# A change to a kernel

A Trainium2 kernel in Tile for eight cores. Each change is traced through the code before it is run; then its result is given, and at the end why.

## The inputs

From the reference program:

~~~python
kernel_name = 'mk_seq_preln_d1_jaxref_r8_a25577'
_drawn_inputs = setup_float32
def setup_float32(seed: int=0):
    np.random.seed(seed)
    _w = jnp.asarray
    def _L0_attn_setup():
        import jax, jax.numpy as jnp
        import numpy as np
        import math
        D_MODEL = 256
        N_HEADS = 16
        D_HEAD = 128
        BATCH = 2
        SEQ = 256
        key = jax.random.key(0)
        ks = jax.random.split(key, 5)
        std = 0.02
        x = jax.random.normal(ks[0], (BATCH, SEQ, D_MODEL), dtype=jnp.float32)
        W_Q = std * jax.random.normal(ks[1], (N_HEADS, D_HEAD, D_MODEL), dtype=jnp.float32)
        W_K = std * jax.random.normal(ks[2], (N_HEADS, D_HEAD, D_MODEL), dtype=jnp.float32)
        W_V = std * jax.random.normal(ks[3], (N_HEADS, D_HEAD, D_MODEL), dtype=jnp.float32)
        W_O = std * jax.random.normal(ks[4], (N_HEADS, D_MODEL, D_HEAD), dtype=jnp.float32)
        return {'x': x, 'W_Q': W_Q, 'W_K': W_K, 'W_V': W_V, 'W_O': W_O}
    _L0_attn_in = _L0_attn_setup()
    def _L0_ffn_setup():
        import jax, jax.numpy as jnp
        import numpy as np
        LN_EPS = 1e-05
        Q_EPS = 1e-05
        def ternary_quantize(w):
            scale = jnp.mean(jnp.abs(w))
            return jnp.clip(jnp.round(w / (scale + Q_EPS)), -1.0, 1.0)
        def layernorm(x, gamma, beta):
            mu = jnp.mean(x, axis=-1, keepdims=True)
            var = jnp.mean(jnp.square(x - mu), axis=-1, keepdims=True)
            return (x - mu) * jax.lax.rsqrt(var + LN_EPS) * gamma + beta
        key = jax.random.key(0)
        k_x, k_w = jax.random.split(key)
        B, S, D_IN, D_OUT = (4, 256, 256, 256)
        x = jax.random.normal(k_x, (B, S, D_IN), dtype=jnp.float32)
        std = np.sqrt(2.0 / D_OUT).astype(np.float32)
        weight = jax.random.normal(k_w, (D_OUT, D_IN), dtype=jnp.float32) * std
        bias = jnp.zeros((D_OUT,), dtype=jnp.float32)
        ln_gamma = jnp.ones((D_IN,), dtype=jnp.float32)
        ln_beta = jnp.zeros((D_IN,), dtype=jnp.float32)
        return {'x': x, 'weight': weight, 'bias': bias, 'ln_gamma': ln_gamma, 'ln_beta': ln_beta}
    _L0_ffn_in = _L0_ffn_setup()
    _d = {'L0_attn_x': _L0_attn_in['x'], 'L0_attn_W_Q': _L0_attn_in['W_Q'], 'L0_attn_W_K': _L0_attn_in['W_K'], 'L0_attn_W_V': _L0_attn_in['W_V'], 'L0_attn_W_O': _L0_attn_in['W_O'], 'L0_ffn_weight': _L0_ffn_in['weight'], 'L0_ffn_bias': _L0_ffn_in['bias'], 'L0_ffn_ln_gamma': _L0_ffn_in['ln_gamma'], 'L0_ffn_ln_beta': _L0_ffn_in['ln_beta']}
    _x0 = _d['L0_attn_x']
    _d['L0_attn_x'] = jax.random.normal(jax.random.fold_in(jax.random.key(0), 1), (2, 1024, 256), dtype=_x0.dtype)
    del _x0
    return _d
def setup_float32(seed=0):
    import zlib
    import numpy as np
    out = dict(_drawn_inputs(seed))
    spreads = {'L0_ffn_bias': (0.0, 0.8), 'L0_ffn_ln_gamma': (1.0, 0.2), 'L0_ffn_ln_beta': (0.0, 0.1)}
    factors = {'L0_attn_W_Q': 8.0, 'L0_attn_W_K': 8.0}
    for name, (base, spread) in spreads.items():
        noise = np.random.default_rng([zlib.crc32(name.encode()), seed]).standard_normal(out[name].shape)
        drawn = base * np.exp(spread * noise) if base else spread * noise
        out[name] = jnp.asarray(drawn.astype(out[name].dtype))
    for name, factor in factors.items():
        out[name] = (out[name] * factor).astype(out[name].dtype)
    return out
def setup_inputs():
    return {k: jnp.asarray(v).astype(jnp.bfloat16) for k, v in setup_float32(0).items()}
~~~

## The kernel

This version passes the check below.

~~~python
import concourse.bass as bass
import concourse.tile as tile
from concourse import mybir
from concourse.masks import make_identity
ACT = mybir.ActivationFunctionType
ALU = mybir.AluOpType
AX = mybir.AxisListType
ET = mybir.EngineType
BF = mybir.dt.bfloat16
F32 = mybir.dt.float32
SCALE = 128.0 ** -0.5
GROUPS = [list(range(8))]
VS = 130
CLAMP = 60.0
SAFE = (2.0 ** -64, 2.0 ** 85)
CH = {
    "H": (512, 512, [(0,), (1,), (2,), (3,), (4,), (5, 7), (6,)]),
    "M": (256, 256, [(0, 1), (2, 3)]),
    "L": (0, 256, [(0, 1)]),
}
class Op:
    def __init__(self, name, engs, deps, prio, fn, acq=None, rel=None, lat=200, ready=0.0):
        self.name, self.engs, self.deps, self.prio, self.fn = name, engs, [d for d in deps if d], prio, fn
        self.acq, self.rel, self.lat, self.ready = acq, rel, lat, ready
        self.done = None
WEIGHT = {"D": 1.3}
class Plan:
    def __init__(self, slots):
        self.ops, self.free = [], dict(slots)
    def op(self, *a, **k):
        o = Op(*a, **k)
        self.ops.append(o)
        return o
    def run(self):
        todo = sorted(self.ops, key=lambda o: o.prio)
        busy, events, t = {}, [], 0.0
        while todo:
            started = True
            while started:
                started = False
                for o in todo:
                    if o.ready > t or any(d.done is None or d.done > t for d in o.deps):
                        continue
                    if o.acq and self.free[o.acq] == 0:
                        continue
                    _, dur, e = min((max(t, busy.get(e, 0.0)) + d * WEIGHT.get(e, 1.0), d, e) for e, d in o.engs.items())
                    if busy.get(e, 0.0) > t:
                        continue
                    busy[e] = t + dur
                    o.done = t + dur + o.lat
                    if o.acq:
                        self.free[o.acq] -= 1
                    if o.rel:
                        events.append((o.done, o.rel))
                    o.fn(e)
                    todo.remove(o)
                    started = True
                    break
            later = [v for v in busy.values() if v > t] + [v for v, _ in events if v > t]
            later += [o.ready for o in todo if o.ready > t]
            later += [o.done for o in self.ops if o.done is not None and o.done > t]
            assert later or not todo, [o.name for o in todo]
            if not later:
                break
            t = min(later)
            for ev in [v for v in events if v[0] <= t]:
                self.free[ev[1]] += 1
                events.remove(ev)
        return t
def input_shard_spec():
    return {}
def kernel(tc, ins, outs):
    nc = tc.nc
    out = outs[0]
    pid = nc.partition_id()
    with tc.sbuf_pool(name="keep", bufs=1) as kp:
        flag = kp.tile([1, 1], mybir.dt.int32, name="flag")
        attend(tc, ins, out, pid, flag)
        unsafe = nc.values_load(flag[0:1, 0:1], min_val=0, max_val=64)
    with tc.If(unsafe != 0, preferred_fallthrough_block=False):
        exact(tc, ins, out)
def attend(tc, ins, out, pid, flag):
    nc = tc.nc
    x = ins["L0_attn_x"]
    wq, wk, wv, wo = (ins["L0_attn_" + n] for n in ("W_Q", "W_K", "W_V", "W_O"))
    wf = ins["L0_ffn_weight"]
    b = pid % 2
    g = pid // 2
    with (
        tc.sbuf_pool(name="const", bufs=1) as cp,
        tc.sbuf_pool(name="work", bufs=2) as wp,
        tc.sbuf_pool(name="pt", bufs=40) as pp,
        tc.psum_pool(name="ps_s", bufs=3) as pss,
        tc.psum_pool(name="ps_z", bufs=2) as psz,
        tc.psum_pool(name="ps_m", bufs=3) as psm,
        tc.manual_schedule(engines={ET.PE, ET.Activation, ET.DVE, ET.Pool, ET.SP}),
    ):
        nc.scalar.preload_act_table_set("natural_log_exp_and_others")
        xs = cp.tile([128, 8, 256], BF, name="xs")
        xr = x[:, :, :].rearrange("b (t p) d -> p (b t) d", p=128)
        def load_x(eng, i):
            eng.dma_start(out=xs[:, 2 * i:2 * i + 2, :], in_=xr[:, bass.ds(b * 8 + 2 * i, 2), :])
        wn = {n: cp.tile([128, 4, 256], BF, name="wn_" + n) for n in "kqv"}
        won = cp.tile([128, 4, 2, 128], BF, name="won")
        def load_w(eng, n, w):
            eng.dma_start(out=wn[n][:], in_=w[bass.ds(g * 4, 4), :, :].rearrange("h e d -> e h d"))
        load_x(nc.sync, 0)
        load_x(nc.scalar, 1)
        load_w(nc.sync, "k", wk)
        load_x(nc.scalar, 2)
        load_x(nc.sync, 3)
        load_w(nc.scalar, "q", wq)
        load_w(nc.sync, "v", wv)
        nc.sync.dma_start(out=won[:], in_=wo[bass.ds(g * 4, 4), :, :].rearrange("h (m p) e -> p h m e", p=128))
        wfn = cp.tile([128, 2, 256], BF, name="wfn")
        nc.sync.dma_start(out=wfn[:], in_=wf[:, :].rearrange("(m p) i -> p m i", p=128))
        gam = cp.tile([128, 2], BF, name="gam")
        bet = cp.tile([128, 2], BF, name="bet")
        bia = cp.tile([1, 256], BF, name="bia")
        nc.sync.dma_start(out=gam[:], in_=ins["L0_ffn_ln_gamma"][:].rearrange("(m p) -> p m", p=128))
        nc.sync.dma_start(out=bet[:], in_=ins["L0_ffn_ln_beta"][:].rearrange("(m p) -> p m", p=128))
        nc.sync.dma_start(out=bia[:], in_=ins["L0_ffn_bias"][:].unsqueeze(0))
        xown = {}
        for c, (t0, n, _) in CH.items():
            T = n // 8
            xown[c] = cp.tile([2 * T, 256], BF, name="xown" + c)
            for bb in range(2):
                nc.sync.dma_start(out=xown[c][bb * T:(bb + 1) * T, :], in_=x[bb, bass.ds(pid * T + t0, T), :])
        dum = cp.tile([128, 512], BF, name="dum")
        nc.vector.memset(dum[:], 0.0)
        eps = cp.tile([128, 1], F32, name="eps")
        nc.vector.memset(eps[:], 1e-5)
        ident = cp.tile([128, 128], BF, name="ident")
        make_identity(nc, ident[:])
        ones = cp.tile([128, 128], BF, name="ones")
        nc.gpsimd.memset(ones[:], 1.0)
        ones32 = cp.tile([128, 128], F32, name="ones32")
        nc.gpsimd.memset(ones32[:], 1.0)
        va = cp.tile([128, 8, 4, VS], BF, name="va")
        nc.gpsimd.memset(va[:, :, :, 128:129], 1.0)
        wT = {n: cp.tile([128, 2, 4, 128], BF, name="wT_" + n) for n in "kqv"}
        woT = cp.tile([128, 4, 2, 128], BF, name="woT")
        xnT = cp.tile([128, 2, 1024], BF, name="xnT")
        kT = cp.tile([128, 4, 1024], BF, name="kT")
        qT = cp.tile([128, 4, 1024], BF, name="qT")
        zT = cp.tile([128, 4, 1024], BF, name="zT")
        xoT = {c: cp.tile([128, 2, CH[c][1] // 4], BF, name="xoT" + c) for c in CH}
        send = {c: cp.tile([128, 8, 2, CH[c][1] // 8], BF, name="send" + c) for c in CH}
        recv = {c: cp.tile([128, 2, 8, CH[c][1] // 8], BF, name="recv" + c) for c in CH}
        every = {c: cp.tile([CH[c][1] // 4, 8, 258], BF, name="every" + c) for c in CH}
        wqT = cp.tile([128, 2, 256], BF, name="wqT")
        wgT = cp.tile([128, 2, 256], BF, name="wgT")
        bias_bc = cp.tile([128, 256], F32, name="bias_bc")
        nws_bc = cp.tile([128, 256], F32, name="nws_bc")
        thr = cp.tile([128, 2], F32, name="thr")
        rall = cp.tile([128, 4, 8], F32, name="rall")
        recips = []
        plan = Plan({"mm": 3, "s": 3, "z": 2})
        T = {}
        def mm(shape, dt=F32):
            return psm.tile(shape, dt, name="mm", tag="mm")
        def copy(e, o, i):
            (nc.vector.tensor_copy if e == "D" else nc.scalar.copy)(o, i)
        PC = 0.53
        def pe(name, cols, deps, prio, fn, acq=None, ready=0.0, n=1):
            return plan.op(name, {"P": cols * PC + 20}, deps, prio, lambda e: fn(), acq=acq, ready=ready, lat=215)
        def evac(name, cols, deps, prio, fn, rel="mm", two=False, only=None):
            d = {"D": (cols / (2 if two else 1) + 64) / 0.96, "A": (cols + 62) / 1.2}
            return plan.op(name, {k: v for k, v in d.items() if only is None or k in only}, deps, prio, fn,
                           rel=rel, lat=165)
        def dve(name, dur, deps, prio, fn, **k):
            return plan.op(name, {"D": dur}, deps, prio, lambda e: fn(), lat=150, **k)
        def act(name, dur, deps, prio, fn, **k):
            return plan.op(name, {"A": dur}, deps, prio, lambda e: fn(), lat=175, **k)
        def pool(name, dur, deps, prio, fn, **k):
            return plan.op(name, {"O": dur}, deps, prio, lambda e: fn(), lat=k.pop("lat", 150), **k)
        def dummies():
            for _ in range(2):
                d = mm([128, 512])
                for _ in range(4):
                    nc.tensor.matmul(d[:], dum[:, 0:128], dum[:], start=True, stop=True)
        pe("dummies", 6400, [], 0, dummies)
        def w_transpose(n, prio, ready):
            def f():
                T["w", n] = mm([128, 8, 128], BF)
                for d in range(2):
                    for h in range(4):
                        nc.tensor.transpose(T["w", n][:, d * 4 + h, :], wn[n][:, h, d * 128:(d + 1) * 128], ident[:])
            o = pe("wt" + n, 1100, [], prio, f, acq="mm", ready=ready)
            return evac("wte" + n, 1024, [o], prio + 1,
                        lambda e: copy(e, wT[n][:].rearrange("p d h e -> p (d h) e"), T["w", n][:]), two=True)
        def wo_transpose(prio, ready):
            def f():
                T["wo"] = mm([128, 8, 128], BF)
                for h in range(4):
                    for m in range(2):
                        nc.tensor.transpose(T["wo"][:, h * 2 + m, :], won[:, h, m, :], ident[:])
            o = pe("wto", 1100, [], prio, f, acq="mm", ready=ready)
            return evac("wtoe", 1024, [o], prio + 1, lambda e: copy(
                e, woT[:].rearrange("p h m e -> p (h m) e"), T["wo"][:]), two=True)
        mv = cp.tile([128, 8, 2], F32, name="mv")
        rs = cp.tile([128, 8], F32, name="rs")
        nb = cp.tile([128, 8], F32, name="nb")
        def ln_pair(i, prio, ready, other):
            st = wp.tile([128, 2, 6], F32, name="st", bufs=4)
            xn = wp.tile([128, 2, 256], BF, name="xn", bufs=4)
            t = slice(2 * i, 2 * i + 2)
            def f_ag():
                for j in range(2):
                    nc.vector.bn_aggr(mv[:, 2 * i + j, :], st[:, j, :])
            def f_xn(e, j):
                k = 2 * i + j
                if e == "A":
                    nc.scalar.activation(xn[:, j, :], xs[:, k, :], ACT.Identity, bias=nb[:, k:k + 1], scale=rs[:, k:k + 1])
                else:
                    (nc.vector if e == "D" else nc.gpsimd).tensor_scalar(
                        xn[:, j, :], xs[:, k, :], mv[:, k, 0:1], rs[:, k:k + 1], ALU.subtract, ALU.mult)
            a = [dve(f"st{i}{j}", 335, [], prio, lambda j=j: nc.vector.bn_stats(st[:, j, :], xs[:, 2 * i + j, :]),
                     ready=ready) for j in range(2)]
            a = dve(f"ag{i}", 150, a, prio, f_ag)
            a = act(f"ln{i}", 188, [a], prio - 9, lambda: nc.scalar.activation(rs[:, t], mv[:, t, 1], ACT.Ln, bias=eps[:]))
            a = act(f"ex{i}", 95, [a], prio - 9, lambda: nc.scalar.activation(rs[:, t], rs[:, t], ACT.Exp, scale=-0.5))
            c = a
            if other == "A":
                c = dve(f"nb{i}", 70, [a], prio - 9, lambda: nc.vector.scalar_tensor_tensor(
                    nb[:, 2 * i:2 * i + 1], mv[:, 2 * i, 0:1], -1.0, rs[:, 2 * i:2 * i + 1], ALU.mult, ALU.mult))
            x0 = plan.op(f"xn{i}0", {"A": 493} if other == "A" else {"O": 900}, [c], prio - 8, lambda e: f_xn(e, 0), lat=170)
            x1 = plan.op(f"xn{i}1", {"D": 256}, [a], prio - 8, lambda e: f_xn(e, 1), lat=150)
            def f_t():
                T["x", i] = mm([128, 2, 2, 128], BF)
                for j in (1, 0):
                    for d in range(2):
                        nc.tensor.transpose(T["x", i][:, d, j, :], xn[:, j, d * 128:(d + 1) * 128], ident[:])
            o = pe(f"xt{i}", 600, [x0, x1], prio - 9, f_t, acq="mm")
            return evac(f"xte{i}", 512, [o], prio - 9, lambda e: copy(
                e, xnT[:, :, i * 256:(i + 1) * 256].rearrange("p d (j t) -> p d j t", j=2), T["x", i][:]), two=True)
        def proj(n, h, hf, deps, prio):
            dst = kT if n == "k" else qT
            def f():
                T[n, h, hf] = mm([128, 512])
                for d in range(2):
                    nc.tensor.matmul(T[n, h, hf][:], wT[n][:, d, h, :], xnT[:, d, hf * 512:(hf + 1) * 512],
                                     start=(d == 0), stop=(d == 1))
            o = pe(f"proj{n}{h}{hf}", 1024, deps, prio, f, acq="mm")
            return evac(f"proje{n}{h}{hf}", 512, [o], prio,
                        lambda e: copy(e, dst[:, h, hf * 512:(hf + 1) * 512], T[n, h, hf][:]))
        def vproj(t, deps, prio):
            def f():
                T["v", t] = mm([128, 4, 128])
                for d in range(2):
                    nc.tensor.matmul(T["v", t][:].rearrange("p h e -> p (h e)"), xnT[:, d, t * 128:(t + 1) * 128],
                                     wT["v"][:, d, :, :].rearrange("p h e -> p (h e)"),
                                     start=(d == 0), stop=(d == 1))
            o = pe(f"v{t}", 1024, deps, prio, f, acq="mm")
            return evac(f"ve{t}", 512, [o], prio, lambda e: copy(e, va[:, t, :, 0:128], T["v", t][:]))
        loc, pdone = {}, {}
        def scores(h, c, i, deps, prio):
            t0, nq, groups = CH[c]
            ms = groups[i]
            cols, col, diag = [], 0, []
            for m in ms:
                q0 = max(t0, m * 128)
                cols.append((m, col, q0, t0 + nq - q0))
                if m * 128 >= t0:
                    diag.append(col)
                col += t0 + nq - q0
            def f():
                s = T["s", h, c, i] = pss.tile([128, 512], F32, name="s")
                p = T["p", h, c, i] = pp.tile([128, 768], BF, name="p")
                for m, co, q0, n in cols:
                    loc[h, c, m] = (p, co, q0)
                    nc.tensor.matmul(s[:, co:co + n], kT[:, h, m * 128:(m + 1) * 128],
                                     qT[:, h, q0:q0 + n], start=True, stop=True)
            sc = wp.tile([128, 512], F32, name="sc", bufs=6)
            def f_c():
                nc.vector.tensor_scalar(sc[:, 0:col], T["s", h, c, i][:, 0:col], CLAMP / SCALE, -CLAMP / SCALE,
                                        ALU.min, ALU.max)
            def f_e():
                nc.scalar.activation(T["p", h, c, i][:, 0:col], sc[:, 0:col], ACT.Exp, scale=SCALE)
            def f_m():
                p = T["p", h, c, i]
                k = len(diag)
                st = diag[1] - diag[0] if k > 1 else 128
                ap = p[:, diag[0]:diag[0] + k * st].rearrange("p (k n) -> p k n", k=k)[:, :, 0:128]
                nc.gpsimd.affine_select(ap, ap, pattern=[[0, k], [1, 128]], compare_op=ALU.is_ge,
                                        fill=0.0, base=0, channel_multiplier=-1)
            o = pe(f"s{h}{c}{i}", col, deps, prio, f, acq="s")
            o = plan.op(f"c{h}{c}{i}", {"D": (col + 64) / 0.96}, [o], prio, lambda e: f_c(), rel="s", lat=165)
            o = plan.op(f"e{h}{c}{i}", {"A": (col + 62) / 1.2}, [o], prio, lambda e: f_e(), lat=175)
            if diag:
                o = pool(f"m{h}{c}{i}", 350 if len(diag) > 1 else 245, [o], prio, f_m)
            for m in ms:
                pdone[h, c, m] = o
        def pv(h, c, jj, deps, prio):
            j0 = CH[c][0] // 128 + jj * 2
            def f():
                zp = T["z", h, c, jj] = psz.tile([128, 2, 256], F32, name="zp")
                for k in range(2):
                    j = j0 + k
                    for m in range(j + 1):
                        p, col, q0 = loc[h, c, m]
                        o = col + j * 128 - q0
                        nc.tensor.matmul(zp[:, k, 0:129], p[:, o:o + 128], va[:, m, h, 0:129],
                                         start=(m == 0), stop=(m == j))
            r = rall[:, h, j0:j0 + 2]
            z = wp.tile([128, 2, 128], BF, name="z", bufs=16)
            def f_z(e):
                zp = T["z", h, c, jj]
                if e == "D":
                    nc.vector.tensor_tensor(z[:], zp[:, :, 0:128], r.unsqueeze(2).to_broadcast([128, 2, 128]),
                                            ALU.mult)
                else:
                    for k in range(2):
                        nc.scalar.activation(z[:, k, :], zp[:, k, 0:128], ACT.Copy, scale=rall[:, h, j0 + k:j0 + k + 1])
            def f_t():
                pt = T["zt", h, c, jj] = mm([128, 256], BF)
                for k in range(2):
                    nc.tensor.transpose(pt[:, k * 128:(k + 1) * 128], z[:, k, :], ident[:])
            ms = range(j0 + 2)
            o = pe(f"pv{h}{c}{jj}", 131 * (2 * j0 + 3), deps + [pdone[h, c, m] for m in ms], prio, f, acq="z")
            rc = dve(f"rc{h}{c}{jj}", 77, [o], prio, lambda: nc.vector.reciprocal(r, T["z", h, c, jj][:, :, 128]))
            o = plan.op(f"zn{h}{c}{jj}", {"D": 335, "A": 520}, [rc], prio, f_z, rel="z", lat=170)
            o = pe(f"zt{h}{c}{jj}", 256, [o], prio - 1, f_t, acq="mm")
            t0 = CH[c][0] + jj * 256
            recips.append(rc)
            return evac(f"zte{h}{c}{jj}", 256, [o], prio - 1,
                        lambda e: copy(e, zT[:, h, t0:t0 + 256], T["zt", h, c, jj][:]), two=True)
        def oproj(c, m, zdeps, prio):
            t0, n, _ = CH[c]
            def part(hs):
                def f():
                    if hs[0] == 0:
                        T["o", c, m] = mm([128, 8, n // 8])
                    for h in hs:
                        nc.tensor.matmul(T["o", c, m][:].rearrange("p s t -> p (s t)"), woT[:, h, m, :],
                                         zT[:, h, t0:t0 + n], start=(h == 0), stop=(h == 3))
                return f
            groups = [(0, 1, 2, 3)] if c == "H" else [(0, 1, 2), (3,)]
            o = None
            for gr in groups:
                o = pe(f"o{c}{m}{gr[0]}", n * len(gr), [o] + [d for h in gr for d in zdeps[h]], prio, part(gr),
                       acq="mm" if gr[0] == 0 else None)
            return evac(f"oe{c}{m}", n, [o], prio, lambda e: copy(e, send[c][:, :, m, :], T["o", c, m][:]))
        def ffn_prep(prio, ready):
            wab = wp.tile([128, 1], F32, name="wab", bufs=1)
            up = wp.tile([128, 512], BF, name="up", bufs=1)
            dn = wp.tile([128, 512], BF, name="dn", bufs=1)
            gamf = wp.tile([128, 2], F32, name="gamf", bufs=1)
            betb = wp.tile([128, 2, 128], BF, name="betb", bufs=1)
            a = dve("wab", 602, [], prio, lambda: nc.vector.tensor_reduce(
                wab[:], wfn[:].rearrange("p m i -> p (m i)"), AX.X, ALU.add, apply_absolute_value=True), ready=ready)
            def f1():
                T["f1"] = mm([128, 1])
                nc.tensor.matmul(T["f1"][:], ones32[:], wab[:], start=True, stop=True)
            a = pe("f1", 200, [a], prio, f1, acq="mm")
            def thr_():
                nc.vector.tensor_scalar(thr[:, 0:1], T["f1"][:], 0.5 / 65536, 0.5e-5, ALU.mult, ALU.add)
                nc.vector.tensor_scalar(thr[:, 1:2], T["f1"][:], -0.5 / 65536, -0.5e-5, ALU.mult, ALU.add)
            a = dve("thr", 140, [a], prio, thr_, rel="mm")
            def f2():
                T["f2"] = mm([128, 2, 2, 128], BF)
                for i in range(2):
                    for m in range(2):
                        nc.tensor.transpose(T["f2"][:, i, m, :], wfn[:, m, i * 128:(i + 1) * 128], ident[:])
            t = pe("f2", 600, [a], prio, f2, acq="mm")
            def tern():
                pf = T["f2"][:].rearrange("p i m o -> p (i m o)")
                nc.vector.tensor_scalar(up[:], pf, thr[:, 0:1], None, ALU.is_gt)
                nc.vector.tensor_scalar(dn[:], pf, thr[:, 1:2], None, ALU.is_lt)
            a = dve("tern", 800, [t], prio, tern, rel="mm")
            a = pool("wqT", 1217, [a], prio, lambda: nc.gpsimd.tensor_tensor(
                wqT[:].rearrange("p i o -> p (i o)"), up[:], dn[:], ALU.subtract))
            k = pool("gamf", 125, [], prio, lambda: nc.gpsimd.tensor_copy(gamf[:], gam[:]), ready=ready + 500)
            w = [pool(f"wg{i}", 894, [a, k], prio, lambda i=i: nc.gpsimd.tensor_scalar(
                wgT[:, i, :], wqT[:, i, :], gamf[:, i:i + 1], None, ALU.mult)) for i in range(2)]
            k = pool("betb", 340, [], prio, lambda: nc.gpsimd.tensor_copy(
                betb[:], bet[:].unsqueeze(2).to_broadcast([128, 2, 128])), ready=ready + 1000)
            def f3():
                psb = T["f3"] = mm([128, 2, 256])
                for i in range(2):
                    nc.tensor.matmul(psb[:, 0, :], betb[:, i, :], wqT[:, i, :], start=(i == 0), stop=False)
                nc.tensor.matmul(psb[:, 0, :], ones[0:1, :], bia[:], start=False, stop=True)
                for i in range(2):
                    nc.tensor.matmul(psb[:, 1, :], ones[:], wgT[:, i, :], start=(i == 0), stop=(i == 1))
            a = pe("f3", 1500, [k] + w, prio, f3, acq="mm")
            a1 = dve("bias", 330, [a], prio, lambda: nc.vector.tensor_copy(bias_bc[:], T["f3"][:, 0, :]))
            a2 = dve("nws", 330, [a, a1], prio, lambda: nc.vector.tensor_scalar(
                nws_bc[:], T["f3"][:, 1, :], -1.0, None, ALU.mult), rel="mm")
            return [a1, a2] + w
        def xown_transpose(c, prio, ready):
            n = CH[c][1] // 4
            def f():
                T["xo", c] = mm([128, 2, n], BF)
                for m in range(2):
                    nc.tensor.transpose(T["xo", c][:, m, :], xown[c][:, m * 128:(m + 1) * 128], ident[0:n, 0:n])
            o = pe("xo" + c, 2 * n + 250, [], prio, f, acq="mm", ready=ready)
            return evac("xoe" + c, 2 * n, [o], prio, lambda e: copy(e, xoT[c][:], T["xo", c][:]), two=True)
        def exchange1(c, deps, prio):
            def f():
                with tc.collective(replica_groups=GROUPS, shared_outs=[recv[c][:]], sems=1, stream="a" + c) as cc:
                    (s,) = cc.sems
                    inc = cc.remote_dma_broadcast_einops(recv[c][:], send[c][:], remote_sem=s,
                                                         rearrange="R P S m t -> S P m R t")
                    cc.wait_inc(s, inc, acquire=[recv[c][:]])
            return pool("x1" + c, 100, deps, prio, f, lat=2500)
        def row_flags(y, n, prio):
            ext = wp.tile([128, 2], F32, name="ext", bufs=1)
            bad = wp.tile([128, 2], F32, name="badrow", bufs=1)
            def f_a():
                rr = rall[:].rearrange("p h j -> p (h j)")
                nc.vector.tensor_reduce(ext[:, 0:1], rr, AX.X, ALU.max)
                nc.vector.tensor_reduce(ext[:, 1:2], rr, AX.X, ALU.min)
            def f_b():
                nc.vector.tensor_scalar(bad[:, 0:1], ext[:, 0:1], 1.0 / SAFE[0], None, ALU.is_gt)
                nc.vector.tensor_scalar(bad[:, 1:2], ext[:, 1:2], 1.0 / SAFE[1], None, ALU.is_lt)
            def f_p():
                T["rf"] = mm([n, 2])
                nc.tensor.matmul(T["rf"][:], ones32[:, 0:n], bad[:], start=True, stop=True)
            a = dve("ext", 200, recips, prio + 2, f_a)
            a = dve("badrow", 150, [a], prio + 2, f_b)
            a = pe("rf", 100, [a], prio + 2, f_p, acq="mm")
            return dve("rfe", 80, [a], prio + 2, lambda: nc.vector.tensor_scalar(
                y[:, 256:258], T["rf"][:], 1.0, None, ALU.min), rel="mm")
        def f_bad():
            T["bad"] = mm([1, 16])
            nc.tensor.matmul(T["bad"][:], ones[0:64, 0:1], every["L"][:, :, 256:258], start=True, stop=True)
        def tail(c, deps, prio):
            n = CH[c][1] // 4
            rv = recv[c][:].rearrange("p m (g b) t -> p g m (b t)", b=2)
            slots = [xoT[c][:]] + [rv[:, gg] for gg in range(4)]
            def f_px():
                px = T["px", c] = psz.tile([n, 2, 128], F32, name="zp")
                for m in range(2):
                    for k, sl in enumerate(slots):
                        nc.tensor.matmul(px[:, m, :], sl[:, m], ident[:], start=(k == 0), stop=(k == 4))
            def f_py():
                py = T["py", c] = mm([n, 256])
                for m in range(2):
                    for k, sl in enumerate(slots):
                        nc.tensor.matmul(py[:], sl[:, m], wgT[:, m, :], start=(m + k == 0), stop=(m == 1 and k == 4))
            st = wp.tile([n, 6], F32, name="st2" + c)
            mv = wp.tile([n, 2], F32, name="mv2" + c)
            rs = wp.tile([n, 1], F32, name="rs2" + c)
            rb = wp.tile([n, 256], F32, name="rb" + c)
            t = wp.tile([n, 256], F32, name="t" + c)
            y = wp.tile([n, 258], BF, name="y" + c)
            flat = lambda: T["px", c][:].rearrange("p m o -> p (m o)")
            a = pe("px" + c, 1400, deps, prio, f_px, acq="z")
            k = pe("py" + c, 2600, deps, prio + 1, f_py, acq="mm")
            s1 = dve("bn" + c, 335, [a], prio, lambda: nc.vector.bn_stats(st[:], flat()))
            s2 = dve("ba" + c, 75, [s1], prio, lambda: nc.vector.bn_aggr(mv[:], st[:]))
            l1 = act("ln" + c, 188, [s2], prio, lambda: nc.scalar.activation(
                rs[:], mv[:, 1:2], ACT.Ln, bias=eps[0:n, :]))
            l2 = act("ex" + c, 95, [l1], prio, lambda: nc.scalar.activation(rs[:], rs[:], ACT.Exp, scale=-0.5))
            d = dve("rb" + c, 335, [a], prio + 1, lambda: nc.vector.tensor_tensor(
                rb[:], flat(), bias_bc[0:n, :], ALU.add), rel="z")
            e = dve("t" + c, 395, [k, s2], prio, lambda: nc.vector.scalar_tensor_tensor(
                t[:], nws_bc[0:n, :], mv[:, 0:1], T["py", c][:], ALU.mult, ALU.add), rel="mm")
            f = dve("y" + c, 395, [e, d, l2], prio, lambda: nc.vector.scalar_tensor_tensor(
                y[:, 0:256], t[:], rs[:], rb[:], ALU.mult, ALU.add))
            m = row_flags(y, n, prio) if c == "L" else pool("y0" + c, 100, [], prio, lambda: nc.gpsimd.memset(y[:, 256:258], 0.0))
            def f_x():
                t0, nn, _ = CH[c]
                tt = nn // 8
                with tc.collective(replica_groups=GROUPS, shared_outs=[every[c][:]], sems=1, stream="g" + c) as cc:
                    (s,) = cc.sems
                    inc = cc.remote_dma_broadcast_einops(every[c][:], y[:], remote_sem=s, repeat="R p f -> S p R f")
                    cc.wait_inc(s, inc, acquire=[every[c][:]])
            o = pool("x2" + c, 100, [f, m], prio, f_x, lat=2800)
            def f_s(bb):
                t0, nn, _ = CH[c]
                tt = nn // 8
                eng = nc.sync if bb == 0 or c != "L" else nc.scalar
                eng.dma_start(out=out[bb, t0:t0 + nn, :].rearrange("(s t) f -> t s f", t=tt),
                              in_=every[c][bb * tt:(bb + 1) * tt, :, 0:256])
            if c == "L":
                checks.append(pe("bad", 60, [o], prio, f_bad, acq="mm"))
            for bb in range(2):
                plan.op(f"st{c}{bb}", {"A" if bb and c == "L" else "SP": 400}, [o], prio, lambda e, bb=bb: f_s(bb))
        R0 = 3600.0
        kx = [ln_pair(i, 10 + i, (3550, 4000, 5250, 5650)[i], "AAOO"[i]) for i in range(4)]
        wk_e = w_transpose("k", 14, 4900)
        wq_e = w_transpose("q", 30, 6450)
        wv_e = w_transpose("v", 31, 7250)
        K = {(0, 0): proj("k", 0, 0, [wk_e] + kx[:2], 32)}
        K[0, 1] = proj("k", 0, 1, [wk_e] + kx[2:], 33)
        Q = {(0, 1): proj("q", 0, 1, [wq_e] + kx[2:], 34)}
        kdep = lambda h, c, i: [Q[h, 1 if c == "H" else 0]] + [K[h, hf] for hf in {m // 4 for m in CH[c][2][i]}]
        ve = [vproj(t, [wv_e, kx[t // 2]], 140 + t) for t in range(8)]
        wo_e = wo_transpose(360, 15000)
        Z = {}
        for h in range(4):
            base = 100 * (h + 1)
            for i in range(7):
                scores(h, "H", i, kdep(h, "H", i), base + i)
            if h < 3:
                for hf in range(2):
                    K[h + 1, hf] = proj("k", h + 1, hf, [wk_e] + kx[2 * hf:2 * hf + 2], base + 30 + hf)
                Q[h + 1, 1] = proj("q", h + 1, 1, [wq_e] + kx[2:], base + 32)
            for jj in range(2):
                Z[h, "H", jj] = pv(h, "H", jj, ve[:6 + 2 * jj], base + 50 + 2 * jj)
            Q[h, 0] = proj("q", h, 0, [wq_e] + kx[:2], base + 60)
        fp = ffn_prep(290, 16000)
        xo = {c: xown_transpose(c, 390, 18000) for c in CH}
        for h in range(4):
            for c, base in (("M", 500), ("L", 600)):
                for i in range(len(CH[c][2])):
                    scores(h, c, i, kdep(h, c, i), base + 10 * h + i)
                Z[h, c, 0] = pv(h, c, 0, ve[:4 if c == "M" else 2], base + 10 * h + 5)
        checks = []
        for c, prio in (("H", 470), ("M", 570), ("L", 670)):
            zd = {h: [Z[h, c, jj] for jj in range(2 if c == "H" else 1)] for h in range(4)}
            oe = [oproj(c, m, zd, prio + m) for m in range(2)]
            xe = exchange1(c, oe, prio)
            tail(c, [xe, xo[c]] + fp, prio + 110 if c != "L" else prio)
        dve("flag", 80, checks, 700, lambda: nc.vector.tensor_reduce(flag[:], T["bad"][:], AX.X, ALU.max))
        plan.run()
def exact(tc, ins, out):
    nc = tc.nc
    x = ins["L0_attn_x"]
    with (
        tc.sbuf_pool(name="xc", bufs=1) as cp,
        tc.sbuf_pool(name="xw", bufs=2) as wp,
        tc.psum_pool(name="xps", bufs=2) as pss,
        tc.psum_pool(name="xpt", bufs=2) as pst,
        tc.psum_pool(name="xpm", bufs=2) as psm,
    ):
        ident = cp.tile([128, 128], BF, name="xident")
        make_identity(nc, ident[:])
        eps = cp.tile([128, 1], F32, name="xeps")
        nc.vector.memset(eps[:], 1e-5)
        ones = cp.tile([128, 128], F32, name="xones")
        nc.vector.memset(ones[:], 1.0)
        one = cp.tile([1, 128], BF, name="xone")
        nc.vector.memset(one[:], 1.0)
        acc = cp.tile([128, 16, 256], F32, name="xacc")
        xnT = cp.tile([128, 2, 2048], BF, name="xxnT")
        def normalise(src, dst):
            st = wp.tile([128, 6], F32, name="xst")
            mv = wp.tile([128, 2], F32, name="xmv")
            rs = wp.tile([128, 1], F32, name="xrs")
            nc.vector.bn_stats(st[:], src)
            nc.vector.bn_aggr(mv[:], st[:])
            nc.scalar.activation(rs[:], mv[:, 1:2], ACT.Ln, bias=eps[:])
            nc.scalar.activation(rs[:], rs[:], ACT.Exp, scale=-0.5)
            nc.vector.tensor_scalar(dst, src, mv[:, 0:1], rs[:], ALU.subtract, ALU.mult)
        def transposed(dst, srcs):
            pt = pst.tile([128, len(srcs), 128], BF, name="xpt")
            for k, sc in enumerate(srcs):
                nc.tensor.transpose(pt[:, k, :], sc, ident[:])
            nc.vector.tensor_copy(dst, pt[:])
        xs = cp.tile([128, 16, 256], BF, name="xxs")
        nc.sync.dma_start(out=xs[:], in_=x[:, :, :].rearrange("b (t p) d -> p (b t) d", p=128))
        for t in range(16):
            nc.vector.tensor_copy(acc[:, t, :], xs[:, t, :])
            xn = wp.tile([128, 2, 128], BF, name="xxn")
            normalise(xs[:, t, :], xn[:].rearrange("p a c -> p (a c)"))
            transposed(xnT[:, :, t * 128:(t + 1) * 128], [xn[:, 0, :], xn[:, 1, :]])
        with tc.For_i(0, 16) as h:
            w = wp.tile([128, 3, 256], BF, name="xwq")
            for i, n in enumerate("KQV"):
                nc.sync.dma_start(out=w[:, i:i + 1, :],
                                  in_=ins["L0_attn_W_" + n][bass.ds(h, 1), :, :].rearrange("h e d -> e h d"))
            wo = wp.tile([128, 2, 128], BF, name="xwo")
            nc.sync.dma_start(out=wo[:], in_=ins["L0_attn_W_O"][bass.ds(h, 1), :, :].rearrange(
                "h (m p) e -> p (h m) e", p=128))
            wT = wp.tile([128, 3, 2, 128], BF, name="xwT")
            for i in range(3):
                transposed(wT[:, i], [w[:, i, 0:128], w[:, i, 128:256]])
            woT = wp.tile([128, 2, 128], BF, name="xwoT")
            transposed(woT[:], [wo[:, 0, :], wo[:, 1, :]])
            for b in range(2):
                kq = wp.tile([128, 2, 1024], BF, name="xkq")
                for i in range(2):
                    for f in range(2):
                        pm = psm.tile([128, 512], F32, name="xpm")
                        for d in range(2):
                            c0 = b * 1024 + f * 512
                            nc.tensor.matmul(pm[:], wT[:, i, d, :], xnT[:, d, c0:c0 + 512], start=(d == 0), stop=(d == 1))
                        nc.vector.tensor_copy(kq[:, i, f * 512:(f + 1) * 512], pm[:])
                v = wp.tile([128, 8, 128], BF, name="xv")
                for t in range(8):
                    pm = psm.tile([128, 512], F32, name="xpm")
                    for d in range(2):
                        c0 = b * 1024 + t * 128
                        nc.tensor.matmul(pm[:, 0:128], xnT[:, d, c0:c0 + 128], wT[:, 2, d, :], start=(d == 0), stop=(d == 1))
                    nc.vector.tensor_copy(v[:, t, :], pm[:, 0:128])
                for j in range(8):
                    n = (j + 1) * 128
                    ps = pss.tile([128, 1024], F32, name="xs")
                    for c0 in range(0, n, 512):
                        c1 = min(n, c0 + 512)
                        nc.tensor.matmul(ps[:, c0:c1], kq[:, 1, j * 128:n], kq[:, 0, c0:c1], start=True, stop=True)
                    s = wp.tile([128, 1024], F32, name="xsm")
                    nc.vector.tensor_scalar(s[:, 0:n], ps[:, 0:n], SCALE, None, ALU.mult)
                    nc.gpsimd.affine_select(s[:, n - 128:n], s[:, n - 128:n], pattern=[[-1, 128]], compare_op=ALU.is_ge,
                                            fill=-1e9, base=0, channel_multiplier=1)
                    mx = wp.tile([128, 1], F32, name="xmx")
                    nc.vector.tensor_reduce(mx[:], s[:, 0:n], AX.X, ALU.max)
                    nc.vector.tensor_scalar(mx[:], mx[:], -1.0, None, ALU.mult)
                    p = wp.tile([128, 1024], BF, name="xp")
                    l = wp.tile([128, 1], F32, name="xl")
                    nc.scalar.activation(p[:, 0:n], s[:, 0:n], ACT.Exp, bias=mx[:], accum_out=l[:])
                    nc.vector.reciprocal(l[:], l[:])
                    pT = wp.tile([128, 8, 128], BF, name="xpT")
                    transposed(pT[:, 0:j + 1], [p[:, m * 128:(m + 1) * 128] for m in range(j + 1)])
                    pm = psm.tile([128, 512], F32, name="xpm")
                    for m in range(j + 1):
                        nc.tensor.matmul(pm[:, 0:128], pT[:, m, :], v[:, m, :], start=(m == 0), stop=(m == j))
                    z = wp.tile([128, 128], BF, name="xz")
                    nc.vector.tensor_scalar(z[:], pm[:, 0:128], l[:], None, ALU.mult)
                    zT = wp.tile([128, 1, 128], BF, name="xzT")
                    transposed(zT[:], [z[:]])
                    pm = psm.tile([128, 512], F32, name="xpm")
                    nc.tensor.matmul(pm[:, 0:256], zT[:, 0, :], woT[:].rearrange("p m e -> p (m e)"), start=True, stop=True)
                    nc.vector.tensor_tensor(acc[:, b * 8 + j, :], acc[:, b * 8 + j, :], pm[:, 0:256], ALU.add)
        wfn = wp.tile([128, 2, 256], BF, name="xwfn")
        nc.sync.dma_start(out=wfn[:], in_=ins["L0_ffn_weight"][:, :].rearrange("(m p) i -> p m i", p=128))
        gam = wp.tile([128, 2], BF, name="xgam")
        bet = wp.tile([128, 2], BF, name="xbet")
        gamf = wp.tile([128, 2], F32, name="xgamf")
        betf = wp.tile([128, 2], F32, name="xbetf")
        bia = wp.tile([1, 256], BF, name="xbia")
        nc.sync.dma_start(out=gam[:], in_=ins["L0_ffn_ln_gamma"][:].rearrange("(m p) -> p m", p=128))
        nc.sync.dma_start(out=bet[:], in_=ins["L0_ffn_ln_beta"][:].rearrange("(m p) -> p m", p=128))
        nc.sync.dma_start(out=bia[:], in_=ins["L0_ffn_bias"][:].unsqueeze(0))
        nc.vector.tensor_copy(gamf[:], gam[:])
        nc.vector.tensor_copy(betf[:], bet[:])
        wab = wp.tile([128, 1], F32, name="xwab")
        nc.vector.tensor_reduce(wab[:], wfn[:].rearrange("p m i -> p (m i)"), AX.X, ALU.add, apply_absolute_value=True)
        pm = psm.tile([128, 512], F32, name="xpm")
        nc.tensor.matmul(pm[:, 0:1], ones[:], wab[:], start=True, stop=True)
        thr = wp.tile([128, 2], F32, name="xthr")
        nc.vector.tensor_scalar(thr[:, 0:1], pm[:, 0:1], 0.5 / 65536, 0.5e-5, ALU.mult, ALU.add)
        nc.vector.tensor_scalar(thr[:, 1:2], pm[:, 0:1], -0.5 / 65536, -0.5e-5, ALU.mult, ALU.add)
        up = wp.tile([128, 2, 256], BF, name="xup")
        dn = wp.tile([128, 2, 256], BF, name="xdn")
        nc.vector.tensor_scalar(up[:], wfn[:], thr[:, 0:1], None, ALU.is_gt)
        nc.vector.tensor_scalar(dn[:], wfn[:], thr[:, 1:2], None, ALU.is_lt)
        nc.vector.tensor_tensor(up[:], up[:], dn[:], ALU.subtract)
        wqT = wp.tile([128, 2, 2, 128], BF, name="xwqT")
        for i in range(2):
            transposed(wqT[:, i], [up[:, m, i * 128:(i + 1) * 128] for m in range(2)])
        for t in range(16):
            xn = wp.tile([128, 2, 128], BF, name="xxn")
            normalise(acc[:, t, :], xn[:].rearrange("p a c -> p (a c)"))
            pt = pst.tile([128, 2, 128], BF, name="xpt")
            yT = wp.tile([128, 2, 128], BF, name="xyT")
            for i in range(2):
                nc.tensor.transpose(pt[:, i, :], xn[:, i, :], ident[:])
                nc.vector.tensor_scalar(yT[:, i, :], pt[:, i, :], gamf[:, i:i + 1], betf[:, i:i + 1], ALU.mult, ALU.add)
            pm = psm.tile([128, 512], F32, name="xpm")
            for i in range(2):
                nc.tensor.matmul(pm[:, 0:256], yT[:, i, :], wqT[:, i].rearrange("p m o -> p (m o)"),
                                 start=(i == 0), stop=False)
            nc.tensor.matmul(pm[:, 0:256], one[:], bia[:], start=False, stop=True)
            y = wp.tile([128, 256], BF, name="xy")
            nc.vector.tensor_tensor(y[:], acc[:, t, :], pm[:, 0:256], ALU.add)
            nc.sync.dma_start(out=out[t // 8, (t % 8) * 128:(t % 8 + 1) * 128, :], in_=y[:])
~~~

## The check

Each version is built for the chip and then run in the instruction-level simulator with its race detector on. The run must end, and the outputs must be finite and agree with the reference within bounds. A version can fail by a data race, a semaphore race, a deadlock, NaN or inf, wrong values, a read of memory that it has not written, or a refusal by the build. The simulator fills memory that was never written with NaN and refuses most reads of bytes that still belong to an earlier tile. Tile gives a tile its slot at its first write; tiles of one tag take their slots in the order in which the code first writes them, while other ready work may be reordered; a deadlock over slots is found when the kernel is built.

## Change 1, to the kernel above

~~~diff
--- before.py
+++ after.py
@@ -155,7 +155,7 @@
         thr = cp.tile([128, 2], F32, name="thr")
         rall = cp.tile([128, 4, 8], F32, name="rall")
         recips = []
-        plan = Plan({"mm": 3, "s": 3, "z": 2})
+        plan = Plan({"mm": 3, "s": 3, "z": 2, "sc": 6})
         T = {}
         def mm(shape, dt=F32):
             return psm.tile(shape, dt, name="mm", tag="mm")
@@ -179,6 +179,10 @@
                 d = mm([128, 512])
                 for _ in range(4):
                     nc.tensor.matmul(d[:], dum[:, 0:128], dum[:], start=True, stop=True)
+        def warm():
+            d = psz.tile([128, 512], F32, name="zp")
+            for _ in range(9):
+                nc.tensor.matmul(d[:], dum[:, 0:128], dum[:], start=True, stop=True)
         pe("dummies", 6400, [], 0, dummies)
         def w_transpose(n, prio, ready):
             def f():
@@ -242,7 +246,7 @@
                     nc.tensor.matmul(T[n, h, hf][:], wT[n][:, d, h, :], xnT[:, d, hf * 512:(hf + 1) * 512],
                                      start=(d == 0), stop=(d == 1))
             o = pe(f"proj{n}{h}{hf}", 1024, deps, prio, f, acq="mm")
-            return evac(f"proje{n}{h}{hf}", 512, [o], prio,
+            return evac(f"proje{n}{h}{hf}", 512, [o], min(prio, 35 + h),
                         lambda e: copy(e, dst[:, h, hf * 512:(hf + 1) * 512], T[n, h, hf][:]))
         def vproj(t, deps, prio):
             def f():
@@ -252,7 +256,7 @@
                                      wT["v"][:, d, :, :].rearrange("p h e -> p (h e)"),
                                      start=(d == 0), stop=(d == 1))
             o = pe(f"v{t}", 1024, deps, prio, f, acq="mm")
-            return evac(f"ve{t}", 512, [o], prio, lambda e: copy(e, va[:, t, :, 0:128], T["v", t][:]))
+            return evac(f"ve{t}", 512, [o], 50, lambda e: copy(e, va[:, t, :, 0:128], T["v", t][:]))
         loc, pdone = {}, {}
         def scores(h, c, i, deps, prio):
             t0, nq, groups = CH[c]
@@ -271,12 +275,12 @@
                     loc[h, c, m] = (p, co, q0)
                     nc.tensor.matmul(s[:, co:co + n], kT[:, h, m * 128:(m + 1) * 128],
                                      qT[:, h, q0:q0 + n], start=True, stop=True)
-            sc = wp.tile([128, 512], F32, name="sc", bufs=6)
             def f_c():
+                sc = T["sc", h, c, i] = wp.tile([128, 512], F32, name="sc", bufs=6)
                 nc.vector.tensor_scalar(sc[:, 0:col], T["s", h, c, i][:, 0:col], CLAMP / SCALE, -CLAMP / SCALE,
                                         ALU.min, ALU.max)
             def f_e():
-                nc.scalar.activation(T["p", h, c, i][:, 0:col], sc[:, 0:col], ACT.Exp, scale=SCALE)
+                nc.scalar.activation(T["p", h, c, i][:, 0:col], T["sc", h, c, i][:, 0:col], ACT.Exp, scale=SCALE)
             def f_m():
                 p = T["p", h, c, i]
                 k = len(diag)
@@ -285,8 +289,8 @@
                 nc.gpsimd.affine_select(ap, ap, pattern=[[0, k], [1, 128]], compare_op=ALU.is_ge,
                                         fill=0.0, base=0, channel_multiplier=-1)
             o = pe(f"s{h}{c}{i}", col, deps, prio, f, acq="s")
-            o = plan.op(f"c{h}{c}{i}", {"D": (col + 64) / 0.96}, [o], prio, lambda e: f_c(), rel="s", lat=165)
-            o = plan.op(f"e{h}{c}{i}", {"A": (col + 62) / 1.2}, [o], prio, lambda e: f_e(), lat=175)
+            o = plan.op(f"c{h}{c}{i}", {"D": (col + 64) / 0.96}, [o], prio, lambda e: f_c(), acq="sc", rel="s", lat=165)
+            o = plan.op(f"e{h}{c}{i}", {"A": (col + 62) / 1.2}, [o], prio, lambda e: f_e(), rel="sc", lat=175)
             if diag:
                 o = pool(f"m{h}{c}{i}", 350 if len(diag) > 1 else 245, [o], prio, f_m)
             for m in ms:
@@ -318,12 +322,12 @@
                     nc.tensor.transpose(pt[:, k * 128:(k + 1) * 128], z[:, k, :], ident[:])
             ms = range(j0 + 2)
             o = pe(f"pv{h}{c}{jj}", 131 * (2 * j0 + 3), deps + [pdone[h, c, m] for m in ms], prio, f, acq="z")
-            rc = dve(f"rc{h}{c}{jj}", 77, [o], prio, lambda: nc.vector.reciprocal(r, T["z", h, c, jj][:, :, 128]))
-            o = plan.op(f"zn{h}{c}{jj}", {"D": 335, "A": 520}, [rc], prio, f_z, rel="z", lat=170)
-            o = pe(f"zt{h}{c}{jj}", 256, [o], prio - 1, f_t, acq="mm")
+            rc = dve(f"rc{h}{c}{jj}", 77, [o], 51, lambda: nc.vector.reciprocal(r, T["z", h, c, jj][:, :, 128]))
+            o = plan.op(f"zn{h}{c}{jj}", {"D": 335, "A": 520}, [rc], 51, f_z, rel="z", lat=170)
+            o = pe(f"zt{h}{c}{jj}", 256, [o], 52, f_t, acq="mm")
             t0 = CH[c][0] + jj * 256
             recips.append(rc)
-            return evac(f"zte{h}{c}{jj}", 256, [o], prio - 1,
+            return evac(f"zte{h}{c}{jj}", 256, [o], 52,
                         lambda e: copy(e, zT[:, h, t0:t0 + 256], T["zt", h, c, jj][:]), two=True)
         def oproj(c, m, zdeps, prio):
             t0, n, _ = CH[c]
@@ -340,7 +344,7 @@
             for gr in groups:
                 o = pe(f"o{c}{m}{gr[0]}", n * len(gr), [o] + [d for h in gr for d in zdeps[h]], prio, part(gr),
                        acq="mm" if gr[0] == 0 else None)
-            return evac(f"oe{c}{m}", n, [o], prio, lambda e: copy(e, send[c][:, :, m, :], T["o", c, m][:]))
+            return evac(f"oe{c}{m}", n, [o], 53, lambda e: copy(e, send[c][:, :, m, :], T["o", c, m][:]))
         def ffn_prep(prio, ready):
             wab = wp.tile([128, 1], F32, name="wab", bufs=1)
             up = wp.tile([128, 512], BF, name="up", bufs=1)
@@ -428,16 +432,27 @@
             n = CH[c][1] // 4
             rv = recv[c][:].rearrange("p m (g b) t -> p g m (b t)", b=2)
             slots = [xoT[c][:]] + [rv[:, gg] for gg in range(4)]
+            if c != "L":
+                part = [wp.tile([128, 2, n], F32, name=f"part{k}" + c, bufs=1) for k in range(3)]
+                x1T = wp.tile([128, 2, n], BF, name="x1T" + c, bufs=1)
+                def add(o, i0, i1):
+                    return lambda: nc.gpsimd.tensor_tensor(o[:], i0, i1, ALU.add)
+                s0 = pool("sum0" + c, 5 * n, deps, prio, add(part[0], slots[0], slots[1]))
+                s1 = pool("sum1" + c, 5 * n, deps, prio, add(part[1], slots[2], slots[3]))
+                s2 = pool("sum2" + c, 5 * n, [s0], prio, add(part[2], part[0][:], slots[4]))
+                s3 = pool("sum3" + c, 5 * n, [s1, s2], prio, add(x1T, part[2][:], part[1][:]))
+                slots, deps = [x1T[:]], deps + [s3]
+            ns = len(slots) - 1
             def f_px():
                 px = T["px", c] = psz.tile([n, 2, 128], F32, name="zp")
                 for m in range(2):
                     for k, sl in enumerate(slots):
-                        nc.tensor.matmul(px[:, m, :], sl[:, m], ident[:], start=(k == 0), stop=(k == 4))
+                        nc.tensor.matmul(px[:, m, :], sl[:, m], ident[:], start=(k == 0), stop=(k == ns))
             def f_py():
                 py = T["py", c] = mm([n, 256])
                 for m in range(2):
                     for k, sl in enumerate(slots):
-                        nc.tensor.matmul(py[:], sl[:, m], wgT[:, m, :], start=(m + k == 0), stop=(m == 1 and k == 4))
+                        nc.tensor.matmul(py[:], sl[:, m], wgT[:, m, :], start=(m + k == 0), stop=(m == 1 and k == ns))
             st = wp.tile([n, 6], F32, name="st2" + c)
             mv = wp.tile([n, 2], F32, name="mv2" + c)
             rs = wp.tile([n, 1], F32, name="rs2" + c)
@@ -445,8 +460,8 @@
             t = wp.tile([n, 256], F32, name="t" + c)
             y = wp.tile([n, 258], BF, name="y" + c)
             flat = lambda: T["px", c][:].rearrange("p m o -> p (m o)")
-            a = pe("px" + c, 1400, deps, prio, f_px, acq="z")
-            k = pe("py" + c, 2600, deps, prio + 1, f_py, acq="mm")
+            a = pe("px" + c, 256 * ns + 300, deps, prio, f_px, acq="z")
+            k = pe("py" + c, 512 * ns + 550, deps, prio + 1, f_py, acq="mm")
             s1 = dve("bn" + c, 335, [a], prio, lambda: nc.vector.bn_stats(st[:], flat()))
             s2 = dve("ba" + c, 75, [s1], prio, lambda: nc.vector.bn_aggr(mv[:], st[:]))
             l1 = act("ln" + c, 188, [s2], prio, lambda: nc.scalar.activation(
@@ -490,29 +505,31 @@
         wo_e = wo_transpose(360, 15000)
         Z = {}
         for h in range(4):
-            base = 100 * (h + 1)
+            if h:
+                for hf in range(2):
+                    K[h, hf] = proj("k", h, hf, [wk_e] + kx[2 * hf:2 * hf + 2], 90 + 10 * h + hf)
+                Q[h, 1] = proj("q", h, 1, [wq_e] + kx[2:], 92 + 10 * h)
             for i in range(7):
-                scores(h, "H", i, kdep(h, "H", i), base + i)
-            if h < 3:
-                for hf in range(2):
-                    K[h + 1, hf] = proj("k", h + 1, hf, [wk_e] + kx[2 * hf:2 * hf + 2], base + 30 + hf)
-                Q[h + 1, 1] = proj("q", h + 1, 1, [wq_e] + kx[2:], base + 32)
+                scores(h, "H", i, kdep(h, "H", i), 95 + 10 * h)
             for jj in range(2):
-                Z[h, "H", jj] = pv(h, "H", jj, ve[:6 + 2 * jj], base + 50 + 2 * jj)
-            Q[h, 0] = proj("q", h, 0, [wq_e] + kx[:2], base + 60)
+                Z[h, "H", jj] = pv(h, "H", jj, ve[:6 + 2 * jj], 300 + 10 * h + 2 * jj)
+        for h in range(4):
+            Q[h, 0] = proj("q", h, 0, [wq_e] + kx[:2], 135 + h)
         fp = ffn_prep(290, 16000)
         xo = {c: xown_transpose(c, 390, 18000) for c in CH}
         for h in range(4):
-            for c, base in (("M", 500), ("L", 600)):
+            for c, base in (("M", 150), ("L", 200)):
                 for i in range(len(CH[c][2])):
                     scores(h, c, i, kdep(h, c, i), base + 10 * h + i)
-                Z[h, c, 0] = pv(h, c, 0, ve[:4 if c == "M" else 2], base + 10 * h + 5)
+                Z[h, c, 0] = pv(h, c, 0, ve[:4 if c == "M" else 2], base + 200 + 10 * h + 5)
         checks = []
-        for c, prio in (("H", 470), ("M", 570), ("L", 670)):
+        for c, prio in (("H", 340), ("M", 390), ("L", 445)):
             zd = {h: [Z[h, c, jj] for jj in range(2 if c == "H" else 1)] for h in range(4)}
             oe = [oproj(c, m, zd, prio + m) for m in range(2)]
             xe = exchange1(c, oe, prio)
-            tail(c, [xe, xo[c]] + fp, prio + 110 if c != "L" else prio)
+            if c == "L":
+                pe("warm", 4608, [oe[1]], 54, warm, acq="z")
+            tail(c, [xe, xo[c]] + fp, 600 if c != "L" else 54)
         dve("flag", 80, checks, 700, lambda: nc.vector.tensor_reduce(flag[:], T["bad"][:], AX.X, ALU.max))
         plan.run()
 def exact(tc, ins, out):
~~~

### Trace

1. The diff, hunk by hunk.
 - `Plan` gains a slot count `"sc": 6`.
 - `warm()` is new: a `[128, 512]` F32 tile named `zp` from `psz`, written by 9 matmuls from `dum`.
 - The priorities of `proje`, `ve`, `rc`, `zn`, `zt`, `zte` and `oe` change.
 - The `sc` tile moves into `f_c` and is stored as `T["sc", h, c, i]`. `c` takes `acq="sc"`, `e` takes `rel="sc"`.
 - `tail` for H and M sums the five slots on GpSimd through `part0..2` (F32) into `x1T` (BF16). `px` and `py` then loop over `slots` with `ns`.
 - The driver creates projections, scores and pv in another order, with new priorities, and adds the op `warm` with `acq="z"`.

2. `sc`. Who writes `T["sc", h, c, i]` before `f_e` reads it? `f_c` does, and `e` depends on `c` in `[o]`, so `o.fn` of `c` has run when `f_e` is emitted. The keys are unique per (h, c, i), so late binding does no harm. Forty tiles share 6 buffers. Tile 7 is first written only once `self.free["sc"]` is above 0, which needs the end of an earlier `e`, already emitted. `e` depends on `c` alone, so the count always comes back. `c` releases `s` while holding `sc`, and nothing holds `sc` while it waits for `s`. No cycle follows.

3. `p` tiles. The new order runs more scores before any pv. Groups: H 7 × 4 = 28, M 2 × 4 = 8, L 1 × 4 = 4, total 40 against `bufs=40`. No `p` slot is ever reused. `z` tiles: 4 × (2 + 1 + 1) = 16 against 16. Both counts are exact and independent of order.

4. Names in the driver. For h = 0, `K[0,0]`, `K[0,1]` and `Q[0,1]` exist before the loop. For h = 1 to 3, `if h:` creates `K[h, 0]`, `K[h, 1]` and `Q[h, 1]` before `scores(h, "H", ...)` calls `kdep`. `Q[h, 0]` for all four heads precedes the M and L loop. `pdone` is filled in `scores` before each `pv`: H chunk 1 has j0 = 6 and needs m 0..7, all in the seven groups. M needs m 0..3 and L needs 0, 1. `loc` is filled when the score op is emitted, and pv depends on it through `pdone`.

5. Slot `z` and `warm`. `acq="z"` has no `rel`. Does the plan starve? `warm` depends on `oe[1]` of L, hence on every L pv. Afterwards one counted slot remains. Each pv gives its slot back through `zn`, which needs only `rc`; each `px` gives it back through `rb`, which needs only `px` and the bias tiles. One slot suffices in sequence, so the plan ends. In the real pool the warm tile has no reader and ends with its ninth matmul, so the plan is the stricter of the two. The tile is 512 × 4 = 2048 bytes, one bank, and the name `zp` shares the tag used by pv and `px`; the banks stay 3 + 2 + 3 = 8. `dum` is filled by `memset(dum[:], 0.0)` at the start. Every warm matmul has `start=True`, so nothing stale is added.

6. Slot `mm`. `oproj` for M takes a slot in part (0,1,2) and finishes only after head 3's `zt`, which also needs `mm`. Can three partial `o` tiles block `zt3M`? M holds two, so L would have to take the third. pv M runs at 355..385 and pv L at 405..435, with `zt` at 52. For `oL0` to start, `Z[2, "L"]` must have passed through `mm` itself. A third slot that comes free likely goes first to `zt3M`, ready earlier and at the same priority 52 as `zt` of L. Other holders such as `proj`, `ve`, `xo`, `f1..f3` and `py` release through an op that needs no further `mm`; the release of `py` waits on `px`, which needs only `z`. No closed chain was found, though it rests on priorities, not on a structural bound.

7. Emission order. An op is emitted only when its `deps` are done, and counted slots are released by already emitted ops, so dependencies point backwards in every engine stream.

8. GpSimd sums. For H, T = 64 and n = 128. `recv` is `[128, 2, 8, 64]`; `rv[:, 0]` is `[128, 2, 128]`, b and t merging because b steps 64 over 64 contiguous elements. `xoT` and `part` are `[128, 2, 128]` too. For M all become `[128, 2, 64]`. Every operand is in SBUF, as the Trainium skill demands of GpSimd, which cannot reach PSUM. `part2` mixes F32 and BF16 inputs. The Trainium skill does not expressly rule on that mixture; it describes elementwise GpSimd arithmetic as fp32.

9. Ordering of those sums. `s0` and `s1` depend on `xe`, whose `cc.wait_inc(..., acquire=[recv[c][:]])` covers `recv`, and on `xoT`. `s2` follows `s0`; `s3` follows `s1` and `s2`. Could consecutive Pool instructions read stale bytes across Q7 cores? Each element stays in its partition, and Tile tracks the read after write besides. `deps + [s3]` puts `px` and `py` after `x1T`.

10. Matmuls. With one slot `ns = 0`: `px` has start and stop on k = 0 for each m; `py` starts at m = 0 and stops at m = 1. With L, `ns = 4` gives the former flags. Operands are BF16 on both sides, `[128, n]` against 128 columns of `ident` or 256 of `wgT`. Only `x1T` rounds, once, to BF16, about the rounding of the BF16 output itself.

11. Space. New bytes per partition: H 3 × 1024 + 512, M 3 × 512 + 256, together 5376. The older tiles add up to about 193,800, so about 199,200 against about 212,800.

12. Collectives. `x1` and `x2` may now come in another order on Pool, but all eight cores run one program, so the order is the same everywhere. Streams and tensors stay separate. `row_flags` depends on `recips`, complete with 16 entries when `tail("L")` is built last. `flag` still waits for `bad`.

13. Weighing. No certain fault appears. The riskiest new accesses are the GpSimd reads of `recv`, closed by `acquire=[recv[c][:]]` and the dependency on `xe`. The remaining risks are a slot cycle over `mm` and the mixed-dtype add. The forecast is that this version passes.

Verdict before the run: it passes the check (chance of passing: 82 in 100).

### Result

The version passed the check.

## Why change 1 passed

A near version deadlocked:

~~~text
concourse.bass_interp.DeadlockException: Deadlock detected!
Tile sc_240 (needed by I-648, InstTensorScalarPtr from kernel.py::280) is waiting for a slot of tag 'sc' (without tag= or offset=, a tile's tag is its name) of pool 'work' (bufs=6); all of that tag's slots are held by sc_232, sc_235, sc_236, sc_237, sc_238, sc_239.
Tile s_658 (needed by I-660, InstMatmult from kernel.py::276) is waiting for a slot of tag 's' (without tag= or offset=, a tile's tag is its name) of pool 'ps_s' (bufs=3); all of that tag's slots are held by s_624, s_630, s_651.
If the tiles on a line above must be live at the same time, raise bufs= for their tag or give some of them another tag.
[cut]
~~~

From that version to this one:

~~~diff
--- before.py
+++ after.py
@@ -156,5 +156,5 @@
         rall = cp.tile([128, 4, 8], F32, name="rall")
         recips = []
-        plan = Plan({"mm": 3, "s": 3, "z": 2})
+        plan = Plan({"mm": 3, "s": 3, "z": 2, "sc": 6})
         T = {}
         def mm(shape, dt=F32):
@@ -276,10 +276,10 @@
                     nc.tensor.matmul(s[:, co:co + n], kT[:, h, m * 128:(m + 1) * 128],
                                      qT[:, h, q0:q0 + n], start=True, stop=True)
-            sc = wp.tile([128, 512], F32, name="sc", bufs=6)
             def f_c():
+                sc = T["sc", h, c, i] = wp.tile([128, 512], F32, name="sc", bufs=6)
                 nc.vector.tensor_scalar(sc[:, 0:col], T["s", h, c, i][:, 0:col], CLAMP / SCALE, -CLAMP / SCALE,
                                         ALU.min, ALU.max)
             def f_e():
-                nc.scalar.activation(T["p", h, c, i][:, 0:col], sc[:, 0:col], ACT.Exp, scale=SCALE)
+                nc.scalar.activation(T["p", h, c, i][:, 0:col], T["sc", h, c, i][:, 0:col], ACT.Exp, scale=SCALE)
             def f_m():
                 p = T["p", h, c, i]
@@ -290,6 +290,6 @@
                                         fill=0.0, base=0, channel_multiplier=-1)
             o = pe(f"s{h}{c}{i}", col, deps, prio, f, acq="s")
-            o = plan.op(f"c{h}{c}{i}", {"D": (col + 64) / 0.96}, [o], prio, lambda e: f_c(), rel="s", lat=165)
-            o = plan.op(f"e{h}{c}{i}", {"A": (col + 62) / 1.2}, [o], prio, lambda e: f_e(), lat=175)
+            o = plan.op(f"c{h}{c}{i}", {"D": (col + 64) / 0.96}, [o], prio, lambda e: f_c(), acq="sc", rel="s", lat=165)
+            o = plan.op(f"e{h}{c}{i}", {"A": (col + 62) / 1.2}, [o], prio, lambda e: f_e(), rel="sc", lat=175)
             if diag:
                 o = pool(f"m{h}{c}{i}", 350 if len(diag) > 1 else 245, [o], prio, f_m)
~~~

The place that broke in the near version is the lead of clamps over exps. `f_c` writes an `sc` tile on VectorE, `f_e` reads it on ScalarE, and the tag has `bufs=6`. Here `"sc": 6`, `acq="sc"` on `c` and `rel="sc"` on `e` make the plan emit a seventh clamp only after an earlier exp has been emitted and finished in its model. So every slot a clamp waits for is freed by an instruction already placed on its engine's queue.

The near version counts `mm`, `s` and `z` but not `sc`. `c` gave back its `s` slot and took `sc` freely, while the new priorities (`min(prio, 35 + h)`, 50, 51, 52) let evacuations go before exps on ScalarE. Its message shows the result: `sc_240` waits with all six slots held, and `s_658` waits with all three `s` slots held, by tiles whose clamps likely are `I-648` itself or sit behind it on VectorE. What held the exps back on ScalarE is not printed; likely an earlier instruction there needs PE work queued behind `s_658`.

The starting kernel has the same uncounted `sc`; likely its old priorities kept exps close behind clamps. The rule, more live tiles than `bufs` in emission order with the reads that would free a slot held behind the waiting writes, fits the message and code; that hold is likely, not printed. Moving `tile()` is not decisive, since a slot is given at first write. No program came from the near build.

The trace in hindsight. The forecast was right. Step 2 decided it: tile 7 "needs the end of an earlier `e`, already emitted", and step 7 generalises this to every counted slot. The recounts hold: 28 + 8 + 4 = 40 `sc` and `p` tiles, 16 `z` tiles, 3584 + 1792 = 5376 new bytes. No conclusion proved false, but step 7 has a gap: `oproj` reads `woT`, yet `wo_e` stands in no `deps`, and the change moves `oproj` of H from priority 470 to 340, ahead of `wo_transpose` at 360. That the transpose is still emitted first rests on the plan's timing, and the run confirms it. Step 2 did not say what happens without the count; the near run supplies that. The result settles, for the build and simulator, the doubt over a slot cycle on `mm` in step 6, which rested on priorities, and the F32 with BF16 GpSimd add in step 8, which rested on no stated rule. Nothing here was run on a chip.

To carry over. When a change reorders or reprioritises work that a planner emits under manual scheduling, check that each tag whose tiles cross engines and are reused has its slots counted in the planner, taken by the first writer and returned by the last reader.
